# Four conditioned residual blocks: linear attention, two scan layers, softmax attention

A Trainium2 kernel in Tile, and a series of changes to it. Each change is traced through the code, then its result is given.

The kernel keeps `x_sb` for both batches in SBUF and runs four residual layers over it: linear attention (`layer0`), a selective scan on gathered rows (`layer1`), a two-direction scan (`layer2`) and softmax attention (`layer3`). TensorE does the projections, transposes and the sum over the 16 states. VectorE does the scans, ScalarE the table functions, GpSimd some elementwise work and the gathers. Pools share slots by tag, and dependencies between engines follow the order in which the code touches each tile. Three sections open their own SBUF pools in turn, the first two under one pair of PSUM pools and the third with its own, while `keep`, `weights` and `small` stay open throughout and take about 72.0 KiB per partition, of the about 208 KiB that the SBUF page of the Trainium skill counts as usable.

## The inputs

The reference program's inputs, by name, type and shape:

~~~text
x: float32 [2, 1024, 256]
cond_2048: float32 [2, 512]
itok_S_0_1023: int32 [1024]
cond_1024: float32 [2, 256]
mask_BxSx1_fk1: float32 [2, 1024, 1]
mask_BxS_ff1: float32 [2, 1024]
L0_cond_ln_w: float32 [256]
L0_cond_ln_b: float32 [256]
L0_cond_Wq: float32 [256, 256]
L0_cond_bq: float32 [256]
L0_cond_Wk: float32 [256, 256]
L0_cond_bk: float32 [256]
L0_cond_Wv: float32 [256, 256]
L0_cond_bv: float32 [256]
L0_cond_W_emb: float32 [512, 512]
L0_cond_b_emb: float32 [512]
L0_cond_ln2_w: float32 [256]
L0_cond_ln2_b: float32 [256]
L0_cond_W_out: float32 [256, 256]
L0_cond_b_out: float32 [256]
L1_cond_W_ada: float32 [512, 768]
L1_cond_b_ada: float32 [768]
L1_cond_gamma: float32 [256]
L1_cond_beta: float32 [256]
L1_cond_W_in: float32 [256, 1024]
L1_cond_conv_w: float32 [512, 1, 4]
L1_cond_conv_b: float32 [512]
L1_cond_W_xp: float32 [512, 96]
L1_cond_W_dt: float32 [64, 512]
L1_cond_b_dt: float32 [512]
L1_cond_A_log: float32 [512, 16]
L1_cond_D_param: float32 [512]
L1_cond_W_out: float32 [512, 256]
L2_cond_norm1_g: float32 [256]
L2_cond_norm1_b: float32 [256]
L2_cond_norm2_g: float32 [256]
L2_cond_norm2_b: float32 [256]
L2_cond_Wx: float32 [512, 256]
L2_cond_bx: float32 [512]
L2_cond_Wz: float32 [512, 256]
L2_cond_bz: float32 [512]
L2_cond_Wf: float32 [256, 512]
L2_cond_bf: float32 [256]
L2_cond_Wada: float32 [768, 512]
L2_cond_bada: float32 [768]
L2_cond_Wc1: float32 [512, 512]
L2_cond_bc1: float32 [512]
L2_cond_Wc2: float32 [512, 512]
L2_cond_bc2: float32 [512]
L2_cond_Wdbc1: float32 [96, 512]
L2_cond_Wdt1: float32 [512, 64]
L2_cond_bdt1: float32 [512]
L2_cond_Alog1: float32 [512, 16]
L2_cond_Dp1: float32 [512]
L2_cond_Wdbc2: float32 [96, 512]
L2_cond_Wdt2: float32 [512, 64]
L2_cond_bdt2: float32 [512]
L2_cond_Alog2: float32 [512, 16]
L2_cond_Dp2: float32 [512]
L3_cond_norm_w: float32 [256]
L3_cond_norm_b: float32 [256]
L3_cond_q_w: float32 [256, 256]
L3_cond_q_b: float32 [256]
L3_cond_k_w: float32 [256, 256]
L3_cond_k_b: float32 [256]
L3_cond_v_w: float32 [256, 256]
L3_cond_v_b: float32 [256]
L3_cond_emb_w: float32 [512, 512]
L3_cond_emb_b: float32 [512]
L3_cond_sb_norm_w: float32 [256]
L3_cond_sb_norm_b: float32 [256]
L3_cond_out_w: float32 [256, 256]
L3_cond_out_b: float32 [256]
~~~

## The kernel

This version passes the check below.

~~~python
from contextlib import ExitStack
import numpy as np
import concourse.bass as bass
import concourse.tile as tile
from concourse import mybir
from concourse._compat import with_exitstack
from concourse.masks import make_identity
F32 = mybir.dt.float32
I32 = mybir.dt.int32
AF = mybir.ActivationFunctionType
ALU = mybir.AluOpType
AX = mybir.AxisListType
PSUM = bass.MemoryType.PSUM
DRAM = bass.MemoryType.DRAM
P = 128
B, T, D = 2, 1024, 256
NB = T // P
E = 512
NM = E // P
NS = 16
R = 64
TH = 512
HD0 = 32
NG = 4
HD3 = 16
EPS = 1e-5
def _vec(v):
    return np.asarray(v).reshape(-1, P).T
def _mat(w):
    w = np.asarray(w)
    return w.reshape(-1, P, w.shape[1]).transpose(1, 0, 2)
def _per_channel(w):
    w = np.asarray(w).reshape(E, -1)
    return w.reshape(NM, P, -1).transpose(1, 0, 2).reshape(P, -1)
def _flat(*parts):
    return np.concatenate([np.asarray(p).reshape(P, -1) for p in parts], axis=1)
def _tall(w):
    w = np.asarray(w)
    return np.concatenate([w, np.zeros((P - w.shape[0], w.shape[1]), w.dtype)], axis=0)
def _interleave_bc(w):
    w = np.asarray(w)
    bc = w[:, R:].reshape(w.shape[0], 2, NS).transpose(0, 2, 1).reshape(w.shape[0], 2 * NS)
    return np.concatenate([w[:, :R], bc], axis=1)
def _pad_heads(w, at=None):
    w = np.asarray(w)
    w = w.reshape(-1, D // HD3, HD3)
    out = np.zeros((w.shape[0], D // HD3, 32), w.dtype)
    out[:, :, :HD3] = w
    if at is not None:
        out[:, :, HD3 + at] = 1.0
    return out.reshape(w.shape[0], -1)
def _columns(a):
    parts = {
        "ln_w": _vec(a["L0_cond_ln_w"]),
        "ln_b": _vec(a["L0_cond_ln_b"]),
        "bk": _vec(a["L0_cond_bk"]),
        "b_emb": _vec(a["L0_cond_b_emb"]),
        "ln2_w": _vec(a["L0_cond_ln2_w"]),
        "ln2_b": _vec(a["L0_cond_ln2_b"]),
        "b_ada1": _vec(a["L1_cond_b_ada"]),
        "gamma": _vec(a["L1_cond_gamma"]),
        "beta": _vec(a["L1_cond_beta"]),
        "conv_w": _per_channel(a["L1_cond_conv_w"]),
        "conv_b": _vec(a["L1_cond_conv_b"]),
        "bdt_0": _vec(a["L1_cond_b_dt"]),
        "D_0": _vec(a["L1_cond_D_param"]),
        "bz": _vec(a["L2_cond_bz"]),
        "bx": _vec(a["L2_cond_bx"]),
        "norm2_g": _vec(a["L2_cond_norm2_g"]),
        "norm2_b": _vec(a["L2_cond_norm2_b"]),
        "bc1": _vec(a["L2_cond_bc1"]),
        "bc2": _vec(a["L2_cond_bc2"]),
        "bdt_1": _vec(a["L2_cond_bdt1"]),
        "bdt_2": _vec(a["L2_cond_bdt2"]),
        "D_1": _vec(a["L2_cond_Dp1"]),
        "D_2": _vec(a["L2_cond_Dp2"]),
        "norm_w": _vec(a["L3_cond_norm_w"]),
        "norm_b": _vec(a["L3_cond_norm_b"]),
        "q_b": _vec(_pad_heads(np.asarray(a["L3_cond_q_b"])[None], 1)),
        "k_b": _vec(_pad_heads(np.asarray(a["L3_cond_k_b"])[None], 0)),
        "emb_b": _vec(a["L3_cond_emb_b"]),
        "sb_w": _vec(a["L3_cond_sb_norm_w"]),
        "sb_b": _vec(a["L3_cond_sb_norm_b"]),
        "A_0": _per_channel(a["L1_cond_A_log"]),
        "A_1": _per_channel(a["L2_cond_Alog1"]),
        "A_2": _per_channel(a["L2_cond_Alog2"]),
    }
    offs, n = {}, 0
    for k, v in parts.items():
        offs[k] = n
        n += v.shape[1]
    return offs, np.concatenate(list(parts.values()), axis=1)
def _layout(a):
    offs, cols = _columns(a)
    cond = np.asarray(a["cond_2048"])
    masks = [
        np.asarray(a["mask_BxSx1_fk1"]).reshape(B, T),
        np.asarray(a["mask_BxS_ff1"]).reshape(B, T),
    ]
    g = lambda name: np.asarray(a[name])
    arrays = {
        "x": g("x"),
        "idx": g("itok_S_0_1023").reshape(NB, P).T,
        "cond": cond.reshape(B, E // P, P).transpose(2, 1, 0),
        "cols": cols,
        "mask_rows": np.stack(masks),
        "mask_cols": np.concatenate([m.reshape(B * NB, P).T for m in masks], axis=1),
        "rows": np.concatenate(
            [
                g("L0_cond_bq"), g("L0_cond_bv"), g("L0_cond_b_out"),
                g("L1_cond_b_ada")[2 * D :],
                g("L2_cond_norm1_g"), g("L2_cond_norm1_b"), g("L2_cond_bada"), g("L2_cond_bf"),
                g("L3_cond_v_b"), g("L3_cond_out_b"),
            ]
        ),
        "w0": _flat(*(_mat(a[f"L0_cond_{n}"]) for n in ("Wq", "Wk", "Wv", "W_out"))),
        "w1a": _flat(_mat(a["L1_cond_W_in"])),
        "w1b": _flat(
            _mat(_interleave_bc(a["L1_cond_W_xp"])), _tall(a["L1_cond_W_dt"]), _mat(a["L1_cond_W_out"])
        ),
        "w2a": _flat(_mat(g("L2_cond_Wz").T), _mat(g("L2_cond_Wx").T)),
        "w2b": _flat(_mat(g("L2_cond_Wc1").T)),
        "w2c": _flat(_mat(g("L2_cond_Wc2").T)),
        "w2d": _flat(
            _mat(_interleave_bc(g("L2_cond_Wdbc1").T)), _mat(_interleave_bc(g("L2_cond_Wdbc2").T)),
            _tall(g("L2_cond_Wdt1").T), _tall(g("L2_cond_Wdt2").T), _mat(g("L2_cond_Wf").T),
        ),
        "w3a": _flat(_mat(_pad_heads(a["L3_cond_q_w"])), _mat(_pad_heads(a["L3_cond_k_w"]))),
        "w3b": _flat(_mat(a["L3_cond_v_w"]), _mat(a["L3_cond_out_w"])),
        "we0": _flat(_mat(a["L0_cond_W_emb"])),
        "we1": _flat(_mat(a["L1_cond_W_ada"])),
        "we2": _flat(_mat(g("L2_cond_Wada").T)),
        "we3": _flat(_mat(a["L3_cond_emb_w"])),
    }
    return offs, {k: np.ascontiguousarray(v) for k, v in arrays.items()}
@with_exitstack
def blocks_kernel(ctx: ExitStack, tc: tile.TileContext, d: dict, out: bass.AP, offs: dict):
    nc = tc.nc
    keep = ctx.enter_context(tc.tile_pool(name="keep", bufs=1))
    wpool = ctx.enter_context(tc.tile_pool(name="weights", bufs=1))
    small = ctx.enter_context(tc.tile_pool(name="small", bufs=2))
    dram = ctx.enter_context(tc.tile_pool(name="scratch", bufs=2, space=DRAM))
    x_sb = keep.tile([P, B * NB, D], F32, name="x_sb")
    for b in range(B):
        for h in range(2):
            k0 = b * NB + h * (NB // 2)
            nc.sync.dma_start(
                x_sb[:, k0 : k0 + NB // 2, :],
                d["x"][b, h * TH : (h + 1) * TH, :].rearrange("(k p) d -> p k d", p=P),
            )
    cols = keep.tile([P, d["cols"].shape[1]], F32, name="cols")
    nc.scalar.dma_start(cols, d["cols"])
    cond = keep.tile([P, E // P, B], F32, name="cond")
    nc.scalar.dma_start(cond, d["cond"])
    mcols = keep.tile([P, 2 * B * NB], F32, name="mcols")
    nc.scalar.dma_start(mcols, d["mask_cols"])
    idx = keep.tile([P, NB], I32, name="idx")
    nc.scalar.dma_start(idx, d["idx"])
    ident = keep.tile([P, P], F32, name="ident")
    make_identity(nc, ident)
    def col(name, i=0, n=1):
        return cols[:, offs[name] + i : offs[name] + i + n]
    def load(name, tag, queue=None):
        t = wpool.tile([P, d[name].shape[1]], F32, name=name, tag=tag, bufs=4 if tag == "w8" else 1)
        (queue or nc.sync).dma_start(t, d[name])
        return t
    def bias_rows(pool, at, n, name):
        t = pool.tile([P, n * D], F32, name=name, bufs=1)
        nc.scalar.dma_start(t, d["rows"][at * D : (at + n) * D].partition_broadcast(P))
        return t
    def view(t, at, kb, n):
        return t[:, at : at + kb * n].rearrange("p (k n) -> p k n", n=n)
    w0 = load("w0", "w8")
    wq, wk, wv, wo = (view(w0, i * 2 * D, 2, D) for i in range(4))
    w1a = load("w1a", "w8")
    w1b = load("w1b", "w8")
    a_neg = keep.tile([P, 3, NM, NS], F32, name="a_neg")
    a_flat = a_neg.rearrange("p a m n -> p (a m n)")
    nc.scalar.activation(a_flat, col("A_0", 0, 3 * NM * NS), AF.Exp)
    nc.vector.tensor_scalar(a_flat, a_flat, -1.0, None, ALU.mult)
    def layernorm(dst, src, nb):
        mv = small.tile([P, nb, 2], F32, name="mv")
        for k in range(nb):
            st = small.tile([P, 6], F32, name="st", bufs=4)
            nc.vector.bn_stats(st, src[:, k, :])
            nc.vector.bn_aggr(mv[:, k, :], st)
        rstd = small.tile([P, nb], F32, name="rstd")
        nc.vector.tensor_scalar(rstd, mv[:, :, 1], EPS, None, ALU.add)
        nc.scalar.activation(rstd, rstd, AF.Sqrt)
        nc.vector.reciprocal(rstd, rstd)
        for k in range(nb):
            nc.vector.tensor_scalar(
                dst[:, k, :], src[:, k, :], mv[:, k, 0:1], rstd[:, k : k + 1], ALU.subtract, ALU.mult
            )
    def to_features(src, evac):
        for kb in range(2):
            for h in range(2):
                ps = mm.tile([P, TH], F32, name="ps")
                for i in range(4):
                    nc.tensor.transpose(
                        ps[:, i * P : (i + 1) * P], src[:, h * 4 + i, kb * P : (kb + 1) * P], ident
                    )
                evac(kb, h, ps)
    def half(h):
        return slice(h * TH, (h + 1) * TH)
    def affine(dst, w, b):
        def evac(kb, h, ps):
            nc.scalar.activation(dst[:, kb, half(h)], ps, AF.Identity, bias=b(kb), scale=w(kb))
        return evac
    def linear_f(w, m0, nm, src, kbs, evac, rows=P):
        for m in range(nm):
            for h in range(2):
                ps = mm.tile([P, TH], F32, name="ps")
                for kb in range(kbs):
                    nc.tensor.matmul(
                        ps[:rows, :],
                        lhsT=w[:, kb, m0 + m * rows : m0 + (m + 1) * rows],
                        rhs=src[:, kb, half(h)],
                        start=kb == 0,
                        stop=kb == kbs - 1,
                    )
                evac(m, h, ps[:rows, :])
    def linear_t(w, src, kbs, evac):
        for k in range(0, NB, 2):
            ps = mm.tile([P, TH], F32, name="ps")
            for j in range(2):
                for kb in range(kbs):
                    nc.tensor.matmul(
                        ps[:, j * D : (j + 1) * D],
                        lhsT=src[:, kb, (k + j) * P : (k + j + 1) * P],
                        rhs=w[:, kb, :],
                        start=kb == 0,
                        stop=kb == kbs - 1,
                    )
            evac(k, ps.rearrange("p (j n) -> p j n", j=2))
    def over(row, n):
        return row.unsqueeze(1).to_broadcast([P, n, D])
    def add_residual(b, bias):
        def evac(k, ps):
            t = work.tile([P, 2, D], F32, name="res", bufs=3)
            nc.vector.tensor_tensor(t, ps, over(bias, 2), ALU.add)
            xs = x_sb[:, b * NB + k : b * NB + k + 2, :]
            nc.gpsimd.tensor_tensor(xs, xs, t, ALU.add)
        return evac
    def add_gated(b, gate, src_of):
        def evac(k, ps):
            t = work.tile([P, 2, D], F32, name="res", bufs=3)
            nc.vector.tensor_tensor(t, src_of(k, ps), over(gate, 2), ALU.mult)
            xs = x_sb[:, b * NB + k : b * NB + k + 2, :]
            nc.gpsimd.tensor_tensor(xs, xs, t, ALU.add)
        return evac
    sc = keep.tile([P, E // P, B], F32, name="sc")
    nc.scalar.activation(sc, cond, AF.Silu)
    mods = {
        n: (keep.tile([P, 2, B], F32, name=f"mod_w{n}"), keep.tile([P, 2, B], F32, name=f"mod_b{n}"))
        for n in (0, 1, 3)
    }
    gate1 = keep.tile([P, B, D], F32, name="gate1")
    gate2 = keep.tile([P, B, D], F32, name="gate2")
    w1m = keep.tile([P, B, D], F32, name="w1m")
    b1m = keep.tile([P, B, D], F32, name="b1m")
    def conditioning(pool):
        scb = pool.tile([P, E // P, B, P], F32, name="scb")
        nc.vector.tensor_copy(scb, sc.unsqueeze(3).to_broadcast([P, E // P, B, P]))
        we = {}
        for n in (0, 1, 2, 3):
            t = pool.tile([P, d[f"we{n}"].shape[1]], F32, name=f"we{n}")
            nc.sync.dma_start(t, d[f"we{n}"])
            we[n] = t.rearrange("p (k n) -> p k n", k=E // P)
        r1 = bias_rows(pool, 3, 1, "r1")
        r2 = bias_rows(pool, 4, 5, "r2")
        def as_columns(n, bias, scale_at, shift_at, w, b):
            ps = mm.tile([P, TH], F32, name="ps")
            for m in range(4):
                for kb in range(E // P):
                    nc.tensor.matmul(
                        ps[:, m * B : (m + 1) * B],
                        lhsT=we[n][:, kb, m * P : (m + 1) * P],
                        rhs=sc[:, kb, :],
                        start=kb == 0,
                        stop=kb == E // P - 1,
                    )
            e = small.tile([P, 4, B], F32, name="e")
            nc.vector.tensor_tensor(
                e,
                ps[:, : 4 * B].rearrange("p (m b) -> p m b", b=B),
                col(bias, 0, 4).unsqueeze(2).to_broadcast([P, 4, B]),
                ALU.add,
            )
            scale, shift = e[:, scale_at : scale_at + 2, :], e[:, shift_at : shift_at + 2, :]
            wm, bm = mods[n]
            cb = lambda name: col(name, 0, 2).unsqueeze(2).to_broadcast([P, 2, B])
            nc.vector.scalar_tensor_tensor(wm, scale, 1.0, cb(w), ALU.add, ALU.mult)
            nc.vector.scalar_tensor_tensor(bm, scale, 1.0, cb(b), ALU.add, ALU.mult)
            nc.vector.tensor_tensor(bm, bm, shift, ALU.add)
        def as_rows(n, b, at, width):
            ps = mm.tile([P, TH], F32, name="ps")
            for kb in range(E // P):
                nc.tensor.matmul(
                    ps[:, :width],
                    lhsT=scb[:, kb, b, :],
                    rhs=we[n][:, kb, at : at + width],
                    start=kb == 0,
                    stop=kb == E // P - 1,
                )
            return ps[:, :width]
        as_columns(0, "b_emb", 0, 2, "ln2_w", "ln2_b")
        as_columns(1, "b_ada1", 2, 0, "gamma", "beta")
        as_columns(3, "emb_b", 0, 2, "sb_w", "sb_b")
        for b in range(B):
            nc.vector.tensor_tensor(gate1[:, b, :], as_rows(1, b, 2 * D, D), r1, ALU.add)
            nc.vector.tensor_tensor(gate2[:, b, :], as_rows(2, b, 2 * D, D), r2[:, 4 * D :], ALU.add)
            ss = pool.tile([P, 2, D], F32, name="ss")
            nc.vector.tensor_tensor(
                ss.rearrange("p a d -> p (a d)"), as_rows(2, b, 0, 2 * D), r2[:, 2 * D : 4 * D], ALU.add
            )
            nc.vector.scalar_tensor_tensor(
                w1m[:, b, :], ss[:, 1, :], 1.0, r2[:, 0:D], ALU.add, ALU.mult
            )
            nc.vector.scalar_tensor_tensor(
                b1m[:, b, :], ss[:, 1, :], 1.0, r2[:, D : 2 * D], ALU.add, ALU.mult
            )
            nc.vector.tensor_tensor(b1m[:, b, :], b1m[:, b, :], ss[:, 0, :], ALU.add)
    def modulated_out(b, y, n, w, bias):
        layernorm(y, y, NB)
        wm, bm = mods[n]
        hT = work.tile([P, 2, T], F32, name="hT", tag="t8")
        def evac(kb, h, ps):
            nc.scalar.activation(
                hT[:, kb, half(h)], ps, AF.Silu, bias=bm[:, kb, b : b + 1], scale=wm[:, kb, b : b + 1]
            )
        to_features(y, evac)
        linear_t(w, hT, 2, add_residual(b, bias))
    def layer0(b):
        xb = x_sb[:, b * NB : (b + 1) * NB, :]
        t8 = lambda name, shape: work.tile(shape, F32, name=name, tag="t8")
        xn = t8("xn", [P, NB, D])
        layernorm(xn, xb, NB)
        xT = t8("xT", [P, 2, T])
        to_features(xn, affine(xT, lambda kb: col("ln_w", kb), lambda kb: col("ln_b", kb)))
        mrow = work.tile([P, T], F32, name="mrow", bufs=2)
        nc.scalar.dma_start(mrow, d["mask_rows"][0, b, :].partition_broadcast(P))
        nc.gpsimd.tensor_scalar(mrow, mrow, -1.0, 1.0, ALU.mult, ALU.add)
        nc.gpsimd.tensor_scalar(mrow, mrow, -1e6, None, ALU.mult)
        kT = t8("kT", [P, 2, T])
        def evac_k(m, h, ps):
            nc.vector.scalar_tensor_tensor(
                kT[:, m, half(h)], ps, col("bk", m), mrow[:, half(h)], ALU.add, ALU.add
            )
        linear_f(wk, 0, 2, xT, 2, evac_k)
        ksum = small.tile([P, 2], F32, name="ksum")
        for m in range(2):
            kmax = small.tile([P, 1], F32, name="kmax")
            nc.vector.tensor_reduce(kmax, kT[:, m, :], AX.X, ALU.max, negate=True)
            nc.scalar.activation(
                kT[:, m, :], kT[:, m, :], AF.Exp, bias=kmax, accum_out=ksum[:, m : m + 1]
            )
        nc.vector.reciprocal(ksum, ksum)
        k = t8("k", [P, NB, D])
        for t in range(0, NB, 2):
            ps = mm.tile([P, TH], F32, name="ps")
            for j in range(2):
                for m in range(2):
                    at = j * D + m * P
                    nc.tensor.transpose(
                        ps[:, at : at + P], kT[:, m, (t + j) * P : (t + j + 1) * P], ident
                    )
            nc.scalar.copy(k[:, t : t + 2, :], ps.rearrange("p (j n) -> p j n", j=2))
        v = t8("v", [P, NB, D])
        def evac_v(t, ps):
            nc.vector.tensor_tensor(v[:, t : t + 2, :], ps, over(bv, 2), ALU.add)
            for j in range(2):
                c = b * NB + t + j
                nc.vector.tensor_scalar(
                    v[:, t + j, :], v[:, t + j, :], mcols[:, c : c + 1], None, ALU.mult
                )
        linear_t(wv, xT, 2, evac_v)
        q = t8("q", [P, NB, D])
        linear_t(
            wq, xT, 2,
            lambda t, ps: nc.vector.tensor_tensor(q[:, t : t + 2, :], ps, over(bq, 2), ALU.add),
        )
        nh = NB * D // HD0
        qh = q.rearrange("p k (h e) -> p (k h) e", e=HD0)
        qmax = small.tile([P, nh], F32, name="qmax")
        nc.vector.tensor_reduce(qmax, qh, AX.X, ALU.max)
        nc.vector.tensor_tensor(qh, qh, qmax.unsqueeze(2).to_broadcast([P, nh, HD0]), ALU.subtract)
        nc.scalar.activation(q, q, AF.Exp)
        qsum = small.tile([P, nh], F32, name="qsum")
        nc.vector.tensor_reduce(qsum, qh, AX.X, ALU.add)
        nc.vector.reciprocal(qsum, qsum)
        nc.gpsimd.tensor_tensor(qh, qh, qsum.unsqueeze(2).to_broadcast([P, nh, HD0]), ALU.mult)
        qT = t8("qT", [P, 2, T])
        to_features(q, lambda kb, h, ps: nc.scalar.copy(qT[:, kb, half(h)], ps))
        att = work.tile([P, 2, P], F32, name="att", bufs=2)
        nc.vector.memset(att, 0.0)
        for m in range(2):
            ps = mm.tile([P, TH], F32, name="ps")
            for t in range(NB):
                nc.tensor.matmul(
                    ps[:, :P],
                    lhsT=k[:, t, m * P : (m + 1) * P],
                    rhs=v[:, t, m * P : (m + 1) * P],
                    start=t == 0,
                    stop=t == NB - 1,
                )
            for j in range(P // HD0):
                s = slice(j * HD0, (j + 1) * HD0)
                nc.vector.tensor_scalar(att[s, m, s], ps[s, s], ksum[s, m : m + 1], None, ALU.mult)
        y = t8("y", [P, NB, D])
        for t in range(0, NB, 2):
            ps = mm.tile([P, TH], F32, name="ps")
            for j in range(2):
                for m in range(2):
                    at = j * D + m * P
                    nc.tensor.matmul(
                        ps[:, at : at + P],
                        lhsT=qT[:, m, (t + j) * P : (t + j + 1) * P],
                        rhs=att[:, m, :],
                        start=True,
                        stop=True,
                    )
            nc.scalar.copy(y[:, t : t + 2, :], ps.rearrange("p (j n) -> p j n", j=2))
        modulated_out(b, y, 0, wo, bo)
    def ssm(n, u, w_dbc, w_dt, finish):
        dbc = work.tile([R + 2 * NS, T], F32, name="dbc", bufs=1)
        linear_f(
            w_dbc, 0, 1, u, NM,
            lambda m, h, ps: nc.scalar.copy(dbc[:, half(h)], ps),
            rows=R + 2 * NS,
        )
        bc_d = dram.tile([2 * NS, T], F32, name="bc_d")
        nc.sync.dma_start(bc_d, dbc[R:, :])
        dt = work.tile([P, NM, T], F32, name="dt", tag="big")
        dtu = work.tile([P, NM, T], F32, name="dtu", tag="big")
        for pair in range(0, NM, 2):
            ex = work.tile([P, 2, T], F32, name="ex", tag="t8")
            for i in range(2):
                m = pair + i
                for h in range(2):
                    ps = mm.tile([P, TH], F32, name="ps")
                    nc.tensor.matmul(
                        ps, lhsT=w_dt[:R, m * P : (m + 1) * P], rhs=dbc[:R, half(h)], start=True, stop=True
                    )
                    nc.scalar.activation(ex[:, i, half(h)], ps, AF.Abs, bias=col(f"bdt_{n}", m))
                    nc.vector.tensor_scalar(
                        dt[:, m, half(h)], ps, col(f"bdt_{n}", m), 0.0, ALU.add, ALU.max
                    )
            lg = dtu[:, pair : pair + 2, :]
            nc.scalar.activation(ex, ex, AF.Exp, scale=-1.0)
            nc.scalar.activation(lg, ex, AF.Ln, bias=1.0)
            for i in range(2):
                m = pair + i
                lost = work.tile([P, T], F32, name="lost", tag="t4")
                nc.vector.tensor_scalar(lost, ex[:, i, :], 1.0, 1.0, ALU.add, ALU.subtract)
                nc.gpsimd.tensor_tensor(lost, ex[:, i, :], lost, ALU.subtract)
                nc.gpsimd.tensor_tensor(lost, lg[:, i, :], lost, ALU.add)
                nc.vector.tensor_tensor(dt[:, m, :], dt[:, m, :], lost, ALU.add)
                nc.gpsimd.tensor_tensor(dtu[:, m, :], dt[:, m, :], u[:, m, :], ALU.mult)
        last = small.tile([P, NS, NM], F32, name="last")
        for h in range(2):
            ys = [accp.tile([P, TH], F32, name="acc") for _ in range(NM)]
            for s in range(NS):
                if s % 2 == 0:
                    bc = work.tile([P, 4, TH], F32, name="bc", bufs=2)
                    nc.sync.dma_start(bc, bc_d[2 * s : 2 * s + 4, half(h)].partition_broadcast(P))
                for m in range(NM):
                    da = work.tile([P, TH], F32, name="da", bufs=3)
                    nc.scalar.activation(
                        da, dt[:, m, half(h)], AF.Exp, scale=a_neg[:, n, m, s : s + 1]
                    )
                    st = work.tile([P, TH], F32, name="state", bufs=4)
                    nc.gpsimd.tensor_tensor(st, dtu[:, m, half(h)], bc[:, 2 * (s % 2), :], ALU.mult)
                    nc.vector.tensor_tensor_scan(
                        st, da, st, 0.0 if h == 0 else last[:, s, m : m + 1], ALU.mult, ALU.add
                    )
                    if h == 0:
                        nc.scalar.copy(last[:, s, m : m + 1], st[:, TH - 1 : TH])
                    eng = nc.gpsimd if m == NM - 1 else nc.vector
                    eng.tensor_tensor(st, st, bc[:, 2 * (s % 2) + 1, :], ALU.mult)
                    nc.tensor.matmul(ys[m], lhsT=ident, rhs=st, start=s == 0, stop=s == NS - 1)
            for m in range(NM):
                finish(m, h, ys[m])
    def layer1(b, xd):
        xg = work.tile([P, NB, D], F32, name="xg", tag="t8")
        for k in range(NB):
            gather(xg[:, k, :], xd, k)
        layernorm(xg, xg, NB)
        hT = work.tile([P, 2, T], F32, name="hT", tag="t8")
        wm, bm = mods[1]
        to_features(
            xg, affine(hT, lambda kb: wm[:, kb, b : b + 1], lambda kb: bm[:, kb, b : b + 1])
        )
        w_in = view(w1a, 0, 2, 2 * E)
        xm = work.tile([P, NM, T], F32, name="xm", tag="big")
        sz = work.tile([P, NM, T], F32, name="sz", tag="big")
        raw = {}
        def evac_x(m, h, ps):
            if h == 0:
                raw[m] = work.tile([P, 3 + T], F32, name="raw", tag="t4")
                nc.vector.memset(raw[m][:, :3], 0.0)
            nc.scalar.copy(raw[m][:, 3 + h * TH : 3 + (h + 1) * TH], ps)
            if h == 0:
                return
            cw = lambda k: col("conv_w", 4 * m + k)
            acc = work.tile([P, T], F32, name="conv", tag="t4")
            nc.vector.tensor_scalar(acc, raw[m][:, 3:], cw(3), col("conv_b", m), ALU.mult, ALU.add)
            for k in range(3):
                nc.vector.scalar_tensor_tensor(
                    acc, raw[m][:, k : k + T], cw(k), acc, ALU.mult, ALU.add
                )
            nc.scalar.activation(xm[:, m, :], acc, AF.Silu)
        linear_f(w_in, 0, NM, hT, 2, evac_x)
        linear_f(
            w_in, E, NM, hT, 2,
            lambda m, h, ps: nc.scalar.activation(sz[:, m, half(h)], ps, AF.Silu),
        )
        nx = NM * (R + 2 * NS)
        def finish(m, h, ps):
            o = xm[:, m, half(h)]
            nc.vector.scalar_tensor_tensor(o, o, col("D_0", m), ps, ALU.mult, ALU.add)
            nc.vector.tensor_tensor(o, o, sz[:, m, half(h)], ALU.mult)
        ssm(0, xm, view(w1b, 0, NM, R + 2 * NS), w1b[:, nx : nx + E], finish)
        y = work.tile([P, NB, D], F32, name="y1", tag="t8")
        yd = dram.tile([T, D], F32, name="yd")
        def evac_y(k, ps):
            nc.scalar.copy(y[:, k : k + 2, :], ps)
        linear_t(view(w1b, nx + E, NM, D), xm, NM, evac_y)
        nc.sync.dma_start(yd.rearrange("(k p) d -> p k d", p=P), y)
        yg = work.tile([P, NB, D], F32, name="yg", tag="t8")
        for k in range(NB):
            gather(yg[:, k, :], yd, k)
        evac = add_gated(b, gate1[:, b, :], lambda k, _: yg[:, k : k + 2, :])
        for k in range(0, NB, 2):
            evac(k, None)
    def gather(dst, src, k):
        nc.gpsimd.indirect_dma_start(
            out=dst,
            out_offset=None,
            in_=src,
            in_offset=bass.IndirectOffsetOnAxis(ap=idx[:, k : k + 1], axis=0),
            bounds_check=T - 1,
            oob_is_err=False,
        )
    def layer2(b):
        xb = x_sb[:, b * NB : (b + 1) * NB, :]
        skip = work.tile([P, NB, D], F32, name="skip", tag="t8")
        layernorm(skip, xb, NB)
        nc.gpsimd.tensor_tensor(skip, skip, over(w1m[:, b, :], NB), ALU.mult)
        nc.vector.tensor_tensor(skip, skip, over(b1m[:, b, :], NB), ALU.add)
        evac = add_gated(b, gate2[:, b, :], lambda _, t: t)
        for k in range(0, NB, 2):
            t = work.tile([P, 2, D], F32, name="sb", tag="res", bufs=3)
            nc.gpsimd.tensor_tensor(t, skip[:, k : k + 2, :], over(bf, 2), ALU.add)
            evac(k, t)
        layernorm(skip, skip, NB)
        xT = work.tile([P, 2, T], F32, name="xT", tag="t8")
        to_features(skip, affine(xT, lambda kb: col("norm2_g", kb), lambda kb: col("norm2_b", kb)))
        mz = work.tile([P, NM, T], F32, name="mz", tag="big")
        linear_f(
            view(w2a, 0, 2, E), 0, NM, xT, 2,
            lambda m, h, ps: nc.vector.tensor_scalar(
                mz[:, m, half(h)], ps, col("bz", m), None, ALU.add
            ),
        )
        z1 = work.tile([P, NM, T], F32, name="z1", tag="big")
        z2 = work.tile([P, NM, T], F32, name="z2", tag="big")
        linear_f(
            view(w2b, 0, NM, E), 0, NM, mz, NM,
            lambda m, h, ps: nc.scalar.activation(
                z1[:, m, half(h)], ps, AF.Identity, bias=col("bc1", m)
            ),
        )
        linear_f(
            view(w2c, 0, NM, E), 0, NM, mz, NM,
            lambda m, h, ps: nc.vector.tensor_scalar(
                z2[:, m, half(1 - h)][:, ::-1], ps, col("bc2", m), None, ALU.add
            ),
        )
        nx, at = NM * (R + 2 * NS), 2 * NM * (R + 2 * NS)
        def finish_of(z, n):
            def finish(m, h, ps):
                o = z[:, m, half(h)]
                nc.vector.scalar_tensor_tensor(o, o, col(f"D_{n}", m), ps, ALU.mult, ALU.add)
            return finish
        ssm(1, z1, view(w2d, 0, NM, R + 2 * NS), w2d[:, at : at + E], finish_of(z1, 1))
        ssm(2, z2, view(w2d, nx, NM, R + 2 * NS), w2d[:, at + E : at + 2 * E], finish_of(z2, 2))
        def evac_x(m, h, ps):
            act = work.tile([P, TH], F32, name="act", tag="da", bufs=3)
            nc.scalar.activation(act, ps, AF.Silu, bias=col("bx", m))
            o = z1[:, m, half(h)]
            nc.vector.tensor_tensor(o, o, z2[:, m, half(1 - h)][:, ::-1], ALU.add)
            nc.gpsimd.tensor_tensor(o, o, act, ALU.mult)
        linear_f(view(w2a, 2 * E, 2, E), 0, NM, xT, 2, evac_x)
        linear_t(
            view(w2d, at + 2 * E, NM, D), z1, NM, add_gated(b, gate2[:, b, :], lambda _, ps: ps)
        )
    def layer3(b, vp, negm, sel):
        xb = x_sb[:, b * NB : (b + 1) * NB, :]
        t8 = lambda name, shape: work.tile(shape, F32, name=name, tag="t8")
        xn = t8("xn", [P, NB, D])
        layernorm(xn, xb, NB)
        xT = t8("xT", [P, 2, T])
        to_features(xn, affine(xT, lambda kb: col("norm_w", kb), lambda kb: col("norm_b", kb)))
        mrow = work.tile([1, T], F32, name="mrow3", bufs=1)
        nc.scalar.dma_start(mrow, d["mask_rows"][1, b : b + 1, :])
        nc.vector.tensor_scalar(mrow, mrow, -1.0, 1.0, ALU.mult, ALU.add)
        nc.vector.tensor_scalar(mrow, mrow, -1e6, None, ALU.mult)
        q = work.tile([P, NG, T], F32, name="q3")
        k = work.tile([P, NG, T], F32, name="k3")
        linear_f(
            view(w3a, 0, 2, E), 0, NG, xT, 2,
            lambda m, h, ps: nc.scalar.activation(
                q[:, m, half(h)], ps, AF.Identity, bias=col("q_b", m)
            ),
        )
        wk3 = view(w3a, 2 * E, 2, E)
        for m in range(NG):
            for h in range(2):
                ps = mm.tile([P, TH], F32, name="ps")
                for kb in range(2):
                    nc.tensor.matmul(
                        ps, lhsT=wk3[:, kb, m * P : (m + 1) * P], rhs=xT[:, kb, half(h)],
                        start=kb == 0, stop=False,
                    )
                nc.tensor.matmul(ps, lhsT=sel, rhs=mrow[:, half(h)], start=False, stop=True)
                nc.vector.tensor_scalar(k[:, m, half(h)], ps, col("k_b", m), None, ALU.add)
        def evac_v(t, ps):
            tmp = work.tile([P, 2, D], F32, name="res", bufs=3)
            nc.vector.tensor_tensor(tmp, ps, over(bv3, 2), ALU.add)
            for j in range(2):
                c = (B + b) * NB + t + j
                nc.gpsimd.tensor_scalar(
                    vp[:, t + j, :, :HD3],
                    tmp[:, j, :].rearrange("p (h e) -> p h e", e=HD3),
                    mcols[:, c : c + 1], None, ALU.mult,
                )
        linear_t(view(w3b, 0, 2, D), xT, 2, evac_v)
        y = t8("y", [P, NB, D])
        for g in range(NG):
            nm = negm[g % 2]
            for t in range(NB):
                for j in range(4):
                    r = slice(32 * j, 32 * j + 32)
                    s = scp.tile([P, 2, TH], F32, name="s")
                    for h in range(2):
                        nc.tensor.matmul(
                            s[:, h, :], lhsT=q[r, g, t * P : (t + 1) * P], rhs=k[r, g, half(h)],
                            start=True, stop=True,
                        )
                    nc.vector.tensor_reduce(
                        nm[:, t, j, HD3 : HD3 + 1], s.rearrange("p a n -> p (a n)"), AX.X, ALU.max,
                        negate=True,
                    )
            for h in range(2):
                ps = mm.tile([P, TH], F32, name="ps")
                for i in range(4):
                    nc.tensor.transpose(
                        ps[:, i * P : (i + 1) * P],
                        nm[:, 4 * h + i, :, :].rearrange("p a e -> p (a e)"),
                        ident,
                    )
                nc.vector.tensor_tensor(q[:, g, half(h)], q[:, g, half(h)], ps, ALU.add)
            for h in range(2):
                av = accp.tile([P, TH], F32, name="av")
                for t in range(NB):
                    for jp in range(2):
                        s = scp.tile([P, 2, TH], F32, name="s")
                        for i in range(2):
                            r = slice(32 * (2 * jp + i), 32 * (2 * jp + i) + 32)
                            nc.tensor.matmul(
                                s[:, i, :], lhsT=k[r, g, t * P : (t + 1) * P], rhs=q[r, g, half(h)],
                                start=True, stop=True,
                            )
                        p = work.tile([P, 2, TH], F32, name="p", bufs=3)
                        nc.scalar.activation(p, s, AF.Exp)
                        for i in range(2):
                            j = 2 * jp + i
                            nc.tensor.matmul(
                                av[32 * j : 32 * j + 32, :], lhsT=vp[:, t, 4 * g + j, :], rhs=p[:, i, :],
                                start=t == 0, stop=t == NB - 1,
                            )
                avs = work.tile([P, TH], F32, name="avs", bufs=2)
                nc.vector.tensor_copy(avs, av)
                ps = mm.tile([P, TH], F32, name="ps")
                for i in range(4):
                    nc.tensor.transpose(
                        ps[:, i * P : (i + 1) * P], avs[:, i * P : (i + 1) * P], ident
                    )
                pv = ps.rearrange("p (t j e) -> p t j e", j=4, e=32)
                rs = small.tile([P, 4, 4], F32, name="rs")
                nc.vector.reciprocal(rs, pv[:, :, :, HD3])
                for i in range(4):
                    nc.vector.tensor_tensor(
                        y[:, 4 * h + i, 64 * g : 64 * (g + 1)].rearrange("p (j e) -> p j e", e=HD3),
                        pv[:, i, :, :HD3],
                        rs[:, i, :].unsqueeze(2).to_broadcast([P, 4, HD3]),
                        ALU.mult,
                    )
        modulated_out(b, y, 3, view(w3b, 2 * D, 2, D), bo3)
    with ExitStack() as first:
        mm = first.enter_context(tc.tile_pool(name="mm", bufs=4, space=PSUM))
        accp = first.enter_context(tc.tile_pool(name="acc", bufs=4, space=PSUM))
        xds = []
        with tc.tile_pool(name="setup", bufs=1) as setup, tc.tile_pool(name="work0", bufs=8) as work:
            r0 = bias_rows(work, 0, 3, "r0")
            bq, bv, bo = (r0[:, i * D : (i + 1) * D] for i in range(3))
            conditioning(setup)
            for b in range(B):
                layer0(b)
                xd = dram.tile([T, D], F32, name="xd")
                nc.sync.dma_start(
                    xd.rearrange("(k p) d -> p k d", p=P), x_sb[:, b * NB : (b + 1) * NB, :]
                )
                xds.append(xd)
        w2a = load("w2a", "w8")
        w2d = load("w2d", "w11")
        w2b = load("w2b", "w8")
        with tc.tile_pool(name="work1", bufs=2) as t8p:
            work = _Tags(t8p, {"t8": 2, "t4": 3, "big": 4})
            for b in range(B):
                layer1(b, xds[b])
            bf = bias_rows(t8p, 9, 1, "bf")
            w2c = load("w2c", "w8")
            for b in range(B):
                layer2(b)
    with ExitStack() as last_layer:
        mm = last_layer.enter_context(tc.tile_pool(name="mm3", bufs=2, space=PSUM))
        accp = last_layer.enter_context(tc.tile_pool(name="av3", bufs=2, space=PSUM))
        scp = last_layer.enter_context(tc.tile_pool(name="s3", bufs=2, space=PSUM))
        t8p = last_layer.enter_context(tc.tile_pool(name="work3", bufs=1))
        work = _Tags(t8p, {"t8": 4})
        w3a = load("w3a", "w8")
        w3b = load("w3b", "w8")
        r3 = bias_rows(t8p, 10, 2, "r3")
        bv3, bo3 = r3[:, :D], r3[:, D:]
        vp = t8p.tile([P, NB, D // HD3, 32], F32, name="vp")
        nc.gpsimd.memset(vp, 0.0)
        nc.gpsimd.memset(vp[:, :, :, HD3 : HD3 + 1], 1.0)
        negm = []
        for i in range(2):
            t = t8p.tile([P, NB, 4, 32], F32, name=f"negm{i}")
            nc.gpsimd.memset(t, 0.0)
            negm.append(t)
        sel = t8p.tile([1, 4, 32], F32, name="sel")
        nc.vector.memset(sel, 0.0)
        nc.vector.memset(sel[:, :, HD3 + 1 : HD3 + 2], 1.0)
        sel = sel.rearrange("p a e -> p (a e)")
        for b in range(B):
            layer3(b, vp, negm, sel)
            nc.sync.dma_start(
                out[b].rearrange("(k p) d -> p k d", p=P), x_sb[:, b * NB : (b + 1) * NB, :]
            )
class _Tags:
    def __init__(self, pool, bufs):
        self.pool, self.bufs = pool, bufs
    def tile(self, shape, dtype, *, name, tag="", bufs=None):
        return self.pool.tile(shape, dtype, name=name, tag=tag, bufs=bufs or self.bufs.get(tag))
def kernel(**inputs):
    import concourse.bacc as bacc
    from concourse.bass_utils import run_bass_kernel_spmd as run
    offs, arrays = _layout(inputs)
    nc = bacc.Bacc("TRN2", target_bir_lowering=False, num_devices=1)
    drams = {
        k: nc.dram_tensor(f"in_{k}", v.shape, mybir.dt.from_np(v.dtype), kind="ExternalInput").ap()
        for k, v in arrays.items()
    }
    out = nc.dram_tensor("out_x", (B, T, D), F32, kind="ExternalOutput").ap()
    with tile.TileContext(nc) as tc:
        blocks_kernel(tc, drams, out, offs)
    r = run(nc, [{f"in_{k}": v for k, v in arrays.items()}], core_ids=[0])
    return r.results[0]["out_x"]
~~~

## The check

Each version is built for the chip and then run in the instruction-level simulator with its race detector on. The run must end, and the outputs must be finite and agree with the reference within bounds. A version can fail by a data race (a PSUM bank conflict among them), a semaphore race, a deadlock, NaN or inf, wrong values, a read of memory that it has not written, or a refusal by the build. The simulator fills memory that was never written with NaN and refuses most reads of bytes that still belong to an earlier tile. Tile gives a tile its slot at its first write; tiles of one tag take their slots in the order in which the code first writes them, while other ready work may be reordered; a deadlock over slots is found when the kernel is built.

## Change 1, to the kernel above

~~~diff
--- before.py
+++ after.py
@@ -503,7 +503,7 @@
             if h == 0:
                 return
             cw = lambda k: col("conv_w", 4 * m + k)
-            acc = work.tile([P, T], F32, name="conv", tag="t4")
+            acc = work.tile([P, T], F32, name="conv", tag="t4", bufs=2)
             nc.vector.tensor_scalar(acc, raw[m][:, 3:], cw(3), col("conv_b", m), ALU.mult, ALU.add)
             for k in range(3):
                 nc.vector.scalar_tensor_tensor(
@@ -717,7 +717,7 @@
         w2d = load("w2d", "w11")
         w2b = load("w2b", "w8")
         with tc.tile_pool(name="work1", bufs=2) as t8p:
-            work = _Tags(t8p, {"t8": 2, "t4": 3, "big": 4})
+            work = _Tags(t8p, {"t8": 2, "big": 4})
             for b in range(B):
                 layer1(b, xds[b])
             bf = bias_rows(t8p, 9, 1, "bf")
~~~

The change gives the `conv` tile an explicit `bufs=2` and removes the `"t4": 3` entry from `work` in the `work1` section, so tag `t4` takes its count from the pool. Two things are to be checked: whether all tiles of tag `t4` ask for one slot count, and whether two slots cover every `raw[m]`, `acc` and `lost` live together in `evac_x` and `ssm`.

`_Tags.tile` passes `bufs=bufs or self.bufs.get(tag)`. With `{"t8": 2, "big": 4}`, the lookup for `t4` gives None, so `raw` and `lost`, which name no count, take the pool's own `bufs=2`. The `conv` tile names 2. All three tiles of the tag ask for two slots, so the counts agree.

`linear_f` runs `m` outside `h`, so the first writes on `t4` go `raw[0]`, `conv`, `raw[1]`, `conv`, eight tiles for `NM` = 4. For one `m` two tiles are live: `raw[m]`, last read by the third `nc.vector.scalar_tensor_tensor`, and `acc`, last read by the `AF.Silu` into `xm`. For its slot, the memset of `raw[m + 1]` waits for the VectorE reads of `raw[m]`, and the next `conv` waits for that Silu. Neither reader waits on a later `t4` tile, so no circle forms.

In `ssm` each `lost` is a chain of four operations ending in the add into `dt[:, m, :]`. The third `lost` waits for the first one's add, which needs only `dt` and its own chain. Two slots cover both functions.

Verdict: it passes the check.

Result: the version passed the check.

## Change 2, on top of change 1

~~~diff
--- before.py
+++ after.py
@@ -717,7 +717,7 @@
         w2d = load("w2d", "w11")
         w2b = load("w2b", "w8")
         with tc.tile_pool(name="work1", bufs=2) as t8p:
-            work = _Tags(t8p, {"t8": 2, "big": 4})
+            work = _Tags(t8p, {"t8": 2, "t4": 3, "big": 4})
             for b in range(B):
                 layer1(b, xds[b])
             bf = bias_rows(t8p, 9, 1, "bf")
~~~

The change puts `"t4": 3` back into `work` for the `work1` section, while the `conv` tile keeps its own `bufs=2`. Two things are to be checked: whether the slot counts asked for by `raw`, `conv` and `lost` under tag `t4` agree as the pool requires, and whether the slots of `t4` fit in SBUF beside the other tiles of `work1`.

`evac_x` allocates `raw[m]` at `h == 0` with `tag="t4"` and no count of its own. `_Tags.tile` computes `bufs or self.bufs.get(tag)`, and the dictionary again holds `"t4": 3`, so `raw[0]` registers the tag in `work1` with three slots. At `m` = 0, `h` = 1 the same function reaches `acc = work.tile([P, T], F32, name="conv", tag="t4", bufs=2)`. Here `bufs` is 2, the `or` keeps it, and the dictionary is not consulted.

A tag names one set of slots in a pool, so it can have only one count. The second tile asks for 2 where the tag already has 3, and the build stops at that `conv` allocation, inside the first `linear_f` of `layer1`. `lost` would ask for 3 and agree with `raw`, but `ssm` is called later and is never reached.

Space is not at issue. The largest `t4` tile is 1027 fp32 values, 4128 bytes padded, so three slots are 12.1 KiB. `work1` would total 133.1 KiB beside 72.0 KiB in the standing pools. The mismatch of 2 against 3 alone refuses the version.

Verdict: the build refuses it.

Result: the version was refused by the build.

~~~text
AssertionError: In a pool, same tags must have the same bufs, align_bytes and offset, but bufs 2 != 3 or align_bytes 32 != 32 or offset None != None for t4
  line 513, in layer1: linear_f(w_in, 0, NM, hT, 2, evac_x)
  line 222, in linear_f: evac(m, h, ps[:rows, :])
  line 506, in evac_x: acc = work.tile([P, T], F32, name="conv", tag="t4", bufs=2)
  line 758, in tile: return self.pool.tile(shape, dtype, name=name, tag=tag, bufs=bufs or self.bufs.get(tag))
~~~

## Change 3, on top of change 1

~~~diff
--- before.py
+++ after.py
@@ -434,7 +434,7 @@
         dt = work.tile([P, NM, T], F32, name="dt", tag="big")
         dtu = work.tile([P, NM, T], F32, name="dtu", tag="big")
         for pair in range(0, NM, 2):
-            ex = work.tile([P, 2, T], F32, name="ex", tag="t8")
+            ex = work.tile([P, 2, T], F32, name="ex", bufs=1)
             for i in range(2):
                 m = pair + i
                 for h in range(2):
@@ -451,7 +451,7 @@
             nc.scalar.activation(lg, ex, AF.Ln, bias=1.0)
             for i in range(2):
                 m = pair + i
-                lost = work.tile([P, T], F32, name="lost", tag="t4")
+                lost = work.tile([P, T], F32, name="lost", tag="t4", bufs=2)
                 nc.vector.tensor_scalar(lost, ex[:, i, :], 1.0, 1.0, ALU.add, ALU.subtract)
                 nc.gpsimd.tensor_tensor(lost, ex[:, i, :], lost, ALU.subtract)
                 nc.gpsimd.tensor_tensor(lost, lg[:, i, :], lost, ALU.add)
~~~

The change moves `ex` in `ssm` from tag `t8` to a single buffer of its own and gives `lost` an explicit `bufs=2`. Two things are to be checked: whether each pair's readers of `ex` finish before the next pair's first write to its only slot, and whether `work1` with this added buffer fits in SBUF beside `keep`, `weights` and `small`.

Each pair writes `ex` with `AF.Abs`, rewrites it with `AF.Exp`, and reads it in `AF.Ln` and in the first two operations on each `lost`. The next pair's `AF.Abs` must wait for those ScalarE, VectorE and GpSimd reads. None of them needs the next `ex`, so one slot serialises the pairs without a circle. `lost` asks for 2, equal to `conv` and to the pool's count used by `raw`.

Without a tag, `ex` becomes a group of its own: 2 × 1024 fp32, 8 KiB. Tag `t8` keeps both slots, since `xg`, `hT`, `skip` and others still use it. `work1` then holds `t8` 16, `t4` 2 × 4128 bytes = 8.06, `big` 64, `res` 6, `dbc` 4, `bc` 16, `da` 6, `state` 8, `bf` 1 and `ex` 8: 137.06 KiB per partition.

Open beside it are `keep` at 26.84 KiB, `weights` at 4 × 8 + 11 = 43 and `small` at 2.13, together 71.97. The sum is 209.03 KiB. The SBUF page of the Trainium skill counts about 208 KiB as usable on trn2, so `work1` cannot be placed.

Verdict: the build refuses it.

Result: the version was refused by the build.

~~~text
ValueError: Not enough space for pool "work1" with 137.0625 kb per partition, max_allocated=0 in MemoryType.SB. There was 135.875 kb per partition left
  Pool allocated at kernel.py:719
  line 770, in kernel: blocks_kernel(tc, drams, out, offs)
~~~

## Change 4, to the kernel above

~~~diff
--- before.py
+++ after.py
@@ -476,8 +476,7 @@
                     )
                     if h == 0:
                         nc.scalar.copy(last[:, s, m : m + 1], st[:, TH - 1 : TH])
-                    eng = nc.gpsimd if m == NM - 1 else nc.vector
-                    eng.tensor_tensor(st, st, bc[:, 2 * (s % 2) + 1, :], ALU.mult)
+                    nc.vector.tensor_tensor(st, st, bc[:, 2 * (s % 2) + 1, :], ALU.mult)
                     nc.tensor.matmul(ys[m], lhsT=ident, rhs=st, start=s == 0, stop=s == NS - 1)
             for m in range(NM):
                 finish(m, h, ys[m])
@@ -595,7 +594,7 @@
         linear_t(
             view(w2d, at + 2 * E, NM, D), z1, NM, add_gated(b, gate2[:, b, :], lambda _, ps: ps)
         )
-    def layer3(b, vp, negm, sel):
+    def layer3(b, vp, qs, negm, sel):
         xb = x_sb[:, b * NB : (b + 1) * NB, :]
         t8 = lambda name, shape: work.tile(shape, F32, name=name, tag="t8")
         xn = t8("xn", [P, NB, D])
@@ -637,15 +636,21 @@
                 )
         linear_t(view(w3b, 0, 2, D), xT, 2, evac_v)
         y = t8("y", [P, NB, D])
+        heads = [slice(32 * j, 32 * j + 32) for j in range(4)]
         for g in range(NG):
-            nm = negm[g % 2]
+            q, nm = qs[g % 2], negm[g % 2]
+            def evac_q(m, h, ps):
+                for j, r in enumerate(heads):
+                    nc.vector.tensor_scalar(
+                        q[r, j, half(h)], ps[r, :], col("q_b", g)[r, :], None, ALU.add
+                    )
+            linear_f(view(w3a, 0, 2, E), g * P, 1, xT, 2, evac_q)
             for t in range(NB):
                 for j in range(4):
-                    r = slice(32 * j, 32 * j + 32)
                     s = scp.tile([P, 2, TH], F32, name="s")
                     for h in range(2):
                         nc.tensor.matmul(
-                            s[:, h, :], lhsT=q[r, g, t * P : (t + 1) * P], rhs=k[r, g, half(h)],
+                            s[:, h, :], lhsT=q[:, j, t * P : (t + 1) * P], rhs=k[:, g, half(h)],
                             start=True, stop=True,
                         )
                     nc.vector.tensor_reduce(
@@ -660,24 +665,24 @@
                         nm[:, 4 * h + i, :, :].rearrange("p a e -> p (a e)"),
                         ident,
                     )
-                nc.vector.tensor_tensor(q[:, g, half(h)], q[:, g, half(h)], ps, ALU.add)
+                for j, r in enumerate(heads):
+                    nc.vector.tensor_tensor(q[r, j, half(h)], q[r, j, half(h)], ps[r, :], ALU.add)
             for h in range(2):
                 av = accp.tile([P, TH], F32, name="av")
                 for t in range(NB):
                     for jp in range(2):
                         s = scp.tile([P, 2, TH], F32, name="s")
                         for i in range(2):
-                            r = slice(32 * (2 * jp + i), 32 * (2 * jp + i) + 32)
                             nc.tensor.matmul(
-                                s[:, i, :], lhsT=k[r, g, t * P : (t + 1) * P], rhs=q[r, g, half(h)],
-                                start=True, stop=True,
+                                s[:, i, :], lhsT=k[:, g, t * P : (t + 1) * P],
+                                rhs=q[:, 2 * jp + i, half(h)], start=True, stop=True,
                             )
                         p = work.tile([P, 2, TH], F32, name="p", bufs=3)
                         nc.scalar.activation(p, s, AF.Exp)
                         for i in range(2):
                             j = 2 * jp + i
                             nc.tensor.matmul(
-                                av[32 * j : 32 * j + 32, :], lhsT=vp[:, t, 4 * g + j, :], rhs=p[:, i, :],
+                                av[heads[j], :], lhsT=vp[:, t, 4 * g + j, :], rhs=p[:, i, :],
                                 start=t == 0, stop=t == NB - 1,
                             )
                 avs = work.tile([P, TH], F32, name="avs", bufs=2)
@@ -737,8 +742,11 @@
         vp = t8p.tile([P, NB, D // HD3, 32], F32, name="vp")
         nc.gpsimd.memset(vp, 0.0)
         nc.gpsimd.memset(vp[:, :, :, HD3 : HD3 + 1], 1.0)
-        negm = []
+        qs, negm = [], []
         for i in range(2):
+            t = t8p.tile([P, 4, T], F32, name=f"q{i}")
+            nc.gpsimd.memset(t, 0.0)
+            qs.append(t)
             t = t8p.tile([P, NB, 4, 32], F32, name=f"negm{i}")
             nc.gpsimd.memset(t, 0.0)
             negm.append(t)
@@ -747,7 +755,7 @@
         nc.vector.memset(sel[:, :, HD3 + 1 : HD3 + 2], 1.0)
         sel = sel.rearrange("p a e -> p (a e)")
         for b in range(B):
-            layer3(b, vp, negm, sel)
+            layer3(b, vp, qs, negm, sel)
             nc.sync.dma_start(
                 out[b].rearrange("(k p) d -> p k d", p=P), x_sb[:, b * NB : (b + 1) * NB, :]
             )
~~~

The change moves the last `ssm` multiply wholly to `nc.vector` and makes `layer3` compute scores over 128 partitions from zeroed per-head tiles `qs`, keeping `q3`. Two things are to be checked: whether `q[:, j, :]` is zero outside `heads[j]` whenever a score matmul reads it, and whether `q0` and `q1` fit in SBUF beside `q3`, `k3`, `vp` and the rest.

`nc.gpsimd.memset(t, 0.0)` clears all of `q0` and `q1`. After it, `evac_q` writes only `q[r, j, half(h)]` with `r` = `heads[j]`, and the later add of the transposed maxima touches the same rows. Across groups and batches the same 32 rows of each `j` are rewritten. The other 96 rows of `q[:, j, :]` stay zero at every score matmul, so this place holds.

Each of `q0` and `q1` is 4 × 1024 fp32, 16 KiB per partition. `layer3` still allocates `q3`, also 16 KiB, and fills it, although the name `q` is rebound to `qs[g % 2]` before any matmul reads it. `work3` holds `t8` 4 × 8 = 32, `r3` 2, `vp` 16, the two `negm` 8, `sel` 0.5, `mrow3` 4, `q3` 16, `k3` 16, `res` 6, `p` 12, `avs` 4 and `qs` 32: 148.5 KiB.

`keep`, `weights` and `small` stay open with 26.84 + 43 + 2.13 = 71.97 KiB. The total of 220.5 KiB exceeds the about 208 KiB that the SBUF page of the Trainium skill gives as usable, so the build cannot place `work3`.

Verdict: the build refuses it.

Result: the version was refused by the build.

~~~text
ValueError: Not enough space for pool "work3" with 148.5 kb per partition, max_allocated=0 in MemoryType.SB. There was 135.875 kb per partition left
  Pool allocated at kernel.py:736
  line 778, in kernel: blocks_kernel(tc, drams, out, offs)
~~~

## Change 5, to the kernel above

~~~diff
--- before.py
+++ after.py
@@ -476,8 +476,7 @@
                     )
                     if h == 0:
                         nc.scalar.copy(last[:, s, m : m + 1], st[:, TH - 1 : TH])
-                    eng = nc.gpsimd if m == NM - 1 else nc.vector
-                    eng.tensor_tensor(st, st, bc[:, 2 * (s % 2) + 1, :], ALU.mult)
+                    nc.vector.tensor_tensor(st, st, bc[:, 2 * (s % 2) + 1, :], ALU.mult)
                     nc.tensor.matmul(ys[m], lhsT=ident, rhs=st, start=s == 0, stop=s == NS - 1)
             for m in range(NM):
                 finish(m, h, ys[m])
@@ -595,7 +594,7 @@
         linear_t(
             view(w2d, at + 2 * E, NM, D), z1, NM, add_gated(b, gate2[:, b, :], lambda _, ps: ps)
         )
-    def layer3(b, vp, negm, sel):
+    def layer3(b, vp, qs, negm, sel):
         xb = x_sb[:, b * NB : (b + 1) * NB, :]
         t8 = lambda name, shape: work.tile(shape, F32, name=name, tag="t8")
         xn = t8("xn", [P, NB, D])
@@ -606,14 +605,7 @@
         nc.scalar.dma_start(mrow, d["mask_rows"][1, b : b + 1, :])
         nc.vector.tensor_scalar(mrow, mrow, -1.0, 1.0, ALU.mult, ALU.add)
         nc.vector.tensor_scalar(mrow, mrow, -1e6, None, ALU.mult)
-        q = work.tile([P, NG, T], F32, name="q3")
         k = work.tile([P, NG, T], F32, name="k3")
-        linear_f(
-            view(w3a, 0, 2, E), 0, NG, xT, 2,
-            lambda m, h, ps: nc.scalar.activation(
-                q[:, m, half(h)], ps, AF.Identity, bias=col("q_b", m)
-            ),
-        )
         wk3 = view(w3a, 2 * E, 2, E)
         for m in range(NG):
             for h in range(2):
@@ -637,15 +629,21 @@
                 )
         linear_t(view(w3b, 0, 2, D), xT, 2, evac_v)
         y = t8("y", [P, NB, D])
+        heads = [slice(32 * j, 32 * j + 32) for j in range(4)]
         for g in range(NG):
-            nm = negm[g % 2]
+            q, nm = qs[g % 2], negm[g % 2]
+            def evac_q(m, h, ps):
+                for j, r in enumerate(heads):
+                    nc.vector.tensor_scalar(
+                        q[r, j, half(h)], ps[r, :], col("q_b", g)[r, :], None, ALU.add
+                    )
+            linear_f(view(w3a, 0, 2, E), g * P, 1, xT, 2, evac_q)
             for t in range(NB):
                 for j in range(4):
-                    r = slice(32 * j, 32 * j + 32)
                     s = scp.tile([P, 2, TH], F32, name="s")
                     for h in range(2):
                         nc.tensor.matmul(
-                            s[:, h, :], lhsT=q[r, g, t * P : (t + 1) * P], rhs=k[r, g, half(h)],
+                            s[:, h, :], lhsT=q[:, j, t * P : (t + 1) * P], rhs=k[:, g, half(h)],
                             start=True, stop=True,
                         )
                     nc.vector.tensor_reduce(
@@ -660,24 +658,24 @@
                         nm[:, 4 * h + i, :, :].rearrange("p a e -> p (a e)"),
                         ident,
                     )
-                nc.vector.tensor_tensor(q[:, g, half(h)], q[:, g, half(h)], ps, ALU.add)
+                for j, r in enumerate(heads):
+                    nc.vector.tensor_tensor(q[r, j, half(h)], q[r, j, half(h)], ps[r, :], ALU.add)
             for h in range(2):
                 av = accp.tile([P, TH], F32, name="av")
                 for t in range(NB):
                     for jp in range(2):
                         s = scp.tile([P, 2, TH], F32, name="s")
                         for i in range(2):
-                            r = slice(32 * (2 * jp + i), 32 * (2 * jp + i) + 32)
                             nc.tensor.matmul(
-                                s[:, i, :], lhsT=k[r, g, t * P : (t + 1) * P], rhs=q[r, g, half(h)],
-                                start=True, stop=True,
+                                s[:, i, :], lhsT=k[:, g, t * P : (t + 1) * P],
+                                rhs=q[:, 2 * jp + i, half(h)], start=True, stop=True,
                             )
                         p = work.tile([P, 2, TH], F32, name="p", bufs=3)
                         nc.scalar.activation(p, s, AF.Exp)
                         for i in range(2):
                             j = 2 * jp + i
                             nc.tensor.matmul(
-                                av[32 * j : 32 * j + 32, :], lhsT=vp[:, t, 4 * g + j, :], rhs=p[:, i, :],
+                                av[heads[j], :], lhsT=vp[:, t, 4 * g + j, :], rhs=p[:, i, :],
                                 start=t == 0, stop=t == NB - 1,
                             )
                 avs = work.tile([P, TH], F32, name="avs", bufs=2)
@@ -737,8 +735,11 @@
         vp = t8p.tile([P, NB, D // HD3, 32], F32, name="vp")
         nc.gpsimd.memset(vp, 0.0)
         nc.gpsimd.memset(vp[:, :, :, HD3 : HD3 + 1], 1.0)
-        negm = []
+        qs, negm = [], []
         for i in range(2):
+            t = t8p.tile([P, 4, T], F32, name=f"q{i}")
+            nc.gpsimd.memset(t, 0.0)
+            qs.append(t)
             t = t8p.tile([P, NB, 4, 32], F32, name=f"negm{i}")
             nc.gpsimd.memset(t, 0.0)
             negm.append(t)
@@ -747,7 +748,7 @@
         nc.vector.memset(sel[:, :, HD3 + 1 : HD3 + 2], 1.0)
         sel = sel.rearrange("p a e -> p (a e)")
         for b in range(B):
-            layer3(b, vp, negm, sel)
+            layer3(b, vp, qs, negm, sel)
             nc.sync.dma_start(
                 out[b].rearrange("(k p) d -> p k d", p=P), x_sb[:, b * NB : (b + 1) * NB, :]
             )
~~~

The change moves the last `ssm` multiply wholly to `nc.vector` and replaces `q3` in `layer3` with zeroed per-head tiles `qs`, filled per group by `evac_q`. Two things are to be checked: whether the tiles of `work3` fit in SBUF with `q0` and `q1` present, and whether `q[:, j, :]` holds only head `j`'s biased rows and zeros at each score matmul.

`work3` holds `t8` 4 × 8 = 32 KiB per partition, `r3` 2, `vp` 16, two `negm` 8, `sel` 0.5, `mrow3` 4, `k3` 16, `res` 6, `p` 12, `avs` 4, and `q0` with `q1` 32. That is 132.5 KiB, with `q3` gone. `keep`, `weights` and `small` add 71.97, so 204.5 KiB lies below the 208 KiB usable, and the pool fits.

For group `g`, `linear_f` starts at column `g * P` with one block of 128, so rows 32`j` to 32`j` + 31 of `ps` are head 4`g` + `j`. `evac_q` overwrites `q[r, j, half(h)]` for both halves with those rows plus `col("q_b", g)[r, :]`. The other 96 rows of slot `j` are written only by the memset. A contraction over 128 partitions with `k[:, g, ...]`, all of which is written, therefore adds only zero products.

The maxima are added to the same rows between the two score passes. Group 2 reuses `q0` by overwriting, ordered after group 0's reads, so no old maximum survives. In `ssm` the multiply keeps its place between the `last` copy and the matmul.

Verdict: it passes the check.

Result: the version passed the check.

## Change 6, to the kernel above

~~~diff
--- before.py
+++ after.py
@@ -476,8 +476,7 @@
                     )
                     if h == 0:
                         nc.scalar.copy(last[:, s, m : m + 1], st[:, TH - 1 : TH])
-                    eng = nc.gpsimd if m == NM - 1 else nc.vector
-                    eng.tensor_tensor(st, st, bc[:, 2 * (s % 2) + 1, :], ALU.mult)
+                    nc.vector.tensor_tensor(st, st, bc[:, 2 * (s % 2) + 1, :], ALU.mult)
                     nc.tensor.matmul(ys[m], lhsT=ident, rhs=st, start=s == 0, stop=s == NS - 1)
             for m in range(NM):
                 finish(m, h, ys[m])
~~~

The change issues the last elementwise multiply of `st` by `bc` in `ssm` on `nc.vector` for every `m`, where the final `m` used `nc.gpsimd`. Two things are to be checked: whether the copy into `last` reads `st[:, TH - 1 : TH]` before the in-place multiply overwrites it, and whether the matmul into `ys[m]` reads `st` only after that multiply.

For `h == 0`, after GpSimd's first write, the code touches `st` in this order: the scan on VectorE rewrites it, `nc.scalar.copy` reads `st[:, TH - 1 : TH]` into `last`, and `nc.vector.tensor_tensor` rewrites `st` in place. The multiply is a write after that read, so it waits for the ScalarE copy as well as for the scan. The wait closes no circle: the copy needs the scan, which comes before the multiply, and a slot of `last`, which no later work holds; ScalarE's next `da` needs `dt` and a slot freed by an earlier scan, so neither waits on this multiply. `last` therefore holds the unmultiplied state that the second half's scan starts from.

`nc.tensor.matmul(ys[m], lhsT=ident, rhs=st, ...)` is the next line to touch `st`, so it reads after the multiply's write on VectorE. This is one dependency per tile for each of the four `m`, including `m` = 3, which previously depended on GpSimd.

The `state` slot is freed by that matmul, and the next user of one of its four slots waits for it. Each `ys[m]` still receives 16 matmuls, with `start` at `s` = 0 and `stop` at `s` = 15. Operands, shapes and slot counts are unchanged, so the sums are the same.

Verdict: it passes the check.

Result: the version passed the check.
